# A change to a kernel

A Trainium2 kernel in raw Bass. Each change is traced through the code before it is run; then its result is given, and at the end why.

## The inputs

The reference program's inputs, by name, type and shape:

~~~text
x: float32 [4, 32, 32, 768]
L0_conv_Wqkv: float32 [768, 2304]
L0_conv_Wproj: float32 [768, 768]
L0_conv_bproj: float32 [768]
L0_conv_rel_pos_h: float32 [63, 64]
L0_conv_rel_pos_w: float32 [63, 64]
L1_conv_qkv_w: float32 [768, 2304]
L1_conv_qkv_b: float32 [2304]
L1_conv_proj_w: float32 [768, 768]
L1_conv_proj_b: float32 [768]
L1_conv_rel_pos_h: float32 [95, 64]
L1_conv_rel_pos_w: float32 [95, 64]
~~~

## The kernel

This version passes the check below. Parts that the changes do not touch are left out, as marked.

~~~python
from contextlib import ExitStack
import concourse.bass as bass
from concourse import mybir
F32 = mybir.dt.float32
F32R = mybir.dt.float32r
ALU = mybir.AluOpType
ACT = mybir.ActivationFunctionType
AX_X = mybir.AxisListType.X
P = 128
LAYERS, B, HW, C = 2, 4, 32, 768
S = HW * HW
HEADS, HD = 12, 64
PAIRS = HEADS // 2
CT = C // P
TT = S // P
GROUPS = 32
HALF = 512
WC = 256
QKV_CHUNKS, PROJ_CHUNKS = 3 * C // WC, C // WC
CHUNKS = QKV_CHUNKS + PROJ_CHUNKS
OFFS = 2 * HW - 1
SCALE = HD ** -0.5
EPS = 1e-5
STEPS = 8
# ... lines 25 to 31 stand in the diff
    with ExitStack() as ctx:
        def sb(name, shape, dt=F32):
            return ctx.enter_context(nc.sbuf_tensor(name, shape, dt))
        def sem(name):
            return ctx.enter_context(nc.semaphore(name))
        sums_dram = nc.dram_tensor("sums_scratch", (LAYERS * B, HEADS, S), F32, kind="Internal").ap()
        recips_dram = nc.dram_tensor("recips_scratch", (LAYERS * B, HEADS, S), F32, kind="Internal").ap()
        qa = [sb("q_even", [P, CT, S]), sb("q_odd", [P, CT, S])]
        xT = qa[0]
        attn = qa[0]
        k32 = sb("k32", [P, CT, S])
        recip = k32
        v32 = sb("v32", [P, TT, C])
        resid = v32
# ... lines 46 to 48 left out
        xin = qa[1][:, :, :].rearrange("p m s -> p (m s)").rearrange("p (t c) -> p t c", t=TT)
        sumrow = sb("sumrow", [P, S])
        codes = sb("codes", [P, S])
# ... lines 52 to 59 left out
        gstat = sb("gstat", [GROUPS, 4])
        cmean = sb("cmean", [P, CT])
        crstd = sb("crstd", [P, CT])
        dev = sb("dev", [P, CT])
# ... lines 64 to 70 stand in the diff
                  sumrow[:, :].rearrange("p (a n) -> p a n", n=P)]
        def windows(e, kind, first, count):
            base = tab[own[e], kind, first:first + 1]
            return bass.AP(tensor=base.tensor, offset=base.offset, ap=[list(base.ap[0]), [1, count], [1, HW]])
        R = sb("R", [P, 18 * S], F32R)
        def rtile(i):
            return R[:, i * S:(i + 1) * S]
        Qh, Kh, Ql, Q3, K3 = ([rtile(7 * e + i) for e in range(2)] for i in range(5))
        V1, V0 = ([rtile(7 * e + i).rearrange("p (t m) -> p t m", t=TT) for e in range(2)] for i in (5, 6))
        Ph = [rtile(14), rtile(15)]
        Pl = [rtile(16), rtile(17)]
        xh = [rtile(3 + 2 * k) for k in range(CT)]
        xl = [rtile(4 + 2 * k) for k in range(CT)]
        def wsplit(slot, low):
            o = (0 if slot else 15 * S) + low * CT * WC
            return R[:, o:o + CT * WC].rearrange("p (k n) -> p k n", k=CT)
        own = [slice(0, HD), slice(HD, P)]
        other = [slice(HD, P), slice(0, HD)]
        first_other = [HD, 0]
        ps = ctx.enter_context(nc.psum_tensor("ps", [P, 8, HALF], F32))
        def D(i):
            return ps[:, 2 * i:2 * i + 2, :].rearrange("p a n -> p (a n)")
# ... lines 93 to 95 left out
        x_loaded = sem("x_loaded")
        resid_loaded = sem("resid_loaded")
        copied = sem("copied")
        w_loaded = [sem("w_loaded0"), sem("w_loaded1")]
        primed = sem("primed")
        gate = sem("gate")
# ... lines 102 to 110 left out
        xn_ready = sem("xn_ready")
        xh_ready = sem("xh_ready")
        xs_ready = sem("xs_ready")
        wh_ready = sem("wh_ready")
        ws_ready = sem("ws_ready")
# ... lines 116 to 118 left out
        rel_done = sem("rel_done")
        rel_act = sem("rel_act")
# ... lines 121 to 127 stand in the diff
        low_ready = sem("low_ready")
        v1_ready = sem("v1_ready")
        v0_ready = sem("v0_ready")
        max_done = sem("max_done")
        max_taken = sem("max_taken")
        row_done = sem("row_done")
        row_ready = sem("row_ready")
        sc_done = sem("sc_done")
        probs_ready = sem("probs_ready")
        lo_ready = sem("lo_ready")
        pv_done = sem("pv_done")
        out_taken = sem("out_taken")
        sum_taken = sem("sum_taken")
        sum_stored = [sem("sum_stored0"), sem("sum_stored1")]
        rs_loaded = sem("rs_loaded")
        rs_ready = sem("rs_ready")
        rs_stored = sem("rs_stored")
# ... lines 145 to 151 stand in the diff
        stored = sem("stored")
        block = ctx.enter_context(nc.Block())
        def rel_out(op, ps, dst, r, base, on_act):
# ... lines 155 to 165 left out
        def _(sp):
# ... lines 167 to 178 left out
            with sp.Fori(0, LAYERS * B) as lb:
# ... lines 180 to 190 left out
                with sp.Fori(0, PAIRS - 1) as p:
                    for e in range(2):
                        sp.wait_ge(sum_taken, 2 * (2 * (PAIRS * lb + p) + e) + 4)
                        sp.sem_inc(gate, 1)
# ... lines 195 to 227 stand in the diff
            sp.sem_inc(gate, 1)
        @block.tensor
        def _(pe):
            def three(out, a, b, first, last):
# ... lines 232 to 264 stand in the diff
                pe.matmul(ps[0:TT, 4, 0:P], nmax[:, e, :], idt[:, :], start=True, stop=True).then_inc(row_done, 1)
            def scores(e, n, u, s, i, guarded=True):
                if i == 0 and u == 0:
                    pe.wait_ge(low_ready, 2 * (n + 1))
# ... lines 269 to 298 left out
            def pair(g, last_pair):
                for t in range(2 * STEPS):
# ... lines 301 to 304 left out
                    for what in ORDER[u]:
# ... lines 306 to 313 left out
                        elif what == "R":
                            max_row(1 - e, n + 1)
                        else:
# ... lines 317 to 325 stand in the diff
                    last = pe.transpose(D(2 + c % 2)[:, t * P:(t + 1) * P], xin[:, t, c * P:(c + 1) * P], idt[:, :])
                last.then_inc(tr_done, 1)
            def group_sums(n, value):
                if value == 0:
# ... lines 330 to 337 left out
            def group_spread(n, value):
                if value == 0:
                    pe.wait_ge(norm_dve, 7 * n + 1)
                else:
                    pe.wait_ge(norm_pool, n + 1)
                for c in range(CT):
                    last = pe.matmul(ps[:, 5 + 2 * value, c:c + 1], membt[:, c, :], gstat[:, 2 * value:2 * value + 1], start=True, stop=True)
# ... lines 345 to 362 stand in the diff
                    qk_tile(m)
                pe.wait_ge(mt_act, CT * (lb + 1))
# ... lines 365 to 367 left out
                for r in range(HW):
# ... lines 369 to 371 left out
                    for i in range(2):
# ... lines 373 to 378 left out
                        M = table.shape[-1]
                        last = pe.matmul(ps[0:M, r % 8, i * CT * HW:(i + 1) * CT * HW].rearrange("p (m w) -> p m w", m=CT),
                                         table, moving, start=True, stop=True)
                    last.then_inc(rel_done, 1)
                pe.wait_ge(rel_act, HW * (lb + 1))
                pe.wait_ge(rel_dve, HW * (lb + 1))
                for m in range(CT, 2 * CT):
# ... lines 386 to 438 stand in the diff
                return act.activation(out, in_, ACT.Copy)
            def w_high(n, j):
                act.wait_ge(w_loaded[j % 2], 16 * (CHUNKS // 2 * n + j // 2 + 1))
                copy(wsplit(j % 2, 0), wraw[:, j % 2, :, :]).then_inc(wh_ready, 1)
            def x_out(n, c):
                act.wait_ge(tr_done, CT * n + c + 1)
                copy(xT[:, c, :], D(2 + c % 2)).then_inc(xt_ready, 1)
# ... lines 446 to 449 left out
            def split_v(e, pr):
                copy(V1[e][:, :, own[e]], v32[:, :, bass.ds(pr * P + e * HD, HD)]).then_inc(v1_ready, 1)
            def exps(u, s):
                act.wait_ge(sc_done, s + 1)
                act.wait_ge(lo_ready, s + 1)
                act.activation(p32[:, u % 2, :], D(u % 2), ACT.Exp).then_inc(probs_ready, 1)
                act.wait_ge(pv_done, s + 1)
                act.activation(Ph[u % 2], D(u % 2), ACT.Exp).then_inc(probs_ready, 1)
            def out_half(e, pr, s, half):
# ... lines 459 to 467 stand in the diff
                    e, u = t // STEPS, t % STEPS
# ... lines 469 to 475 stand in the diff
                        split_v(1 - e, p + e)
                    if u == ROW_AT and not last_pair:
                        act.wait_ge(sc_done, STEPS * (n + 1))
                        key_high(e, p + 1)
# ... lines 480 to 502 stand in the diff
                for e, at_row, at_col in ((0, 64, 96), (1, 0, 32)):
                    for dst, at, first in ((by_row, at_row, 0), (by_col[0], at_col, 0), (by_col[1], at_col, 24)):
                        kind, count = int(dst is not by_row), dst.shape[1]
                        copy(dst[own[e], :, at:at + HW], windows(e, kind, first, count)).then_inc(tab_ready, 1)
# ... lines 507 to 513 left out
                for r in range(HW):
                    act.wait_ge(rel_done, HW * lb + r + 1)
                    rel_out(act.activation, ps, qa[1], r, 0, True).then_inc(rel_act, 1)
# ... lines 517 to 558 stand in the diff
                dve.tensor_tensor(Pl[u % 2], p32[:, u % 2, :], Ph[u % 2], ALU.subtract).then_inc(lo_ready, 1)
            def query_high(e, pr):
                dve.tensor_copy(Qh[e], qa[e][:, bass.ds(pr, 1), :].rearrange("p a s -> p (a s)")).then_inc(qh_ready, 1)
            def row(e, n):
                dve.wait_ge(row_done, n + 1)
                r = first_other[e]
                dve.tensor_tensor(Q3[e][r:r + TT, :].rearrange("p (t q) -> p t q", t=TT),
                                  ps[0:TT, 4:5, 0:P].to_broadcast([TT, TT, P]),
                                  codes[0:TT, :].rearrange("p (t q) -> p t q", t=TT), ALU.mult).then_inc(row_ready, 1)
            def sum_half(e, g, s, half):
                dve.wait_ge(pv_done, s + 3)
                if half == 0:
# ... lines 571 to 595 stand in the diff
                        dve.wait_ge(sc_done, STEPS * (n + 1))
                        query_high(e, p + 1)
                    ahead = 2 if u > ROW_AT else 1
# ... lines 599 to 621 stand in the diff
                    dve.bn_stats(stats[:, c, 6 * half:6 * half + 6], xT[:, c, half * HALF:(half + 1) * HALF]).then_inc(stat_ready, 1)
            def x_aggregate(n):
                dve.wait_ge(stat_ready, 2 * CT * (n + 1))
                dve.sem_inc(gate, 1)
                for c in range(CT):
                    dve.bn_aggr(mv[:, c, :], stats[:, c, :]).then_inc(aggr_ready, 1)
# ... lines 628 to 642 left out
            def normalise(n):
                dve.wait_ge(norm_pe, 4 * n + 4)
                dve.tensor_copy(crstd[:, :], ps[:, 7, 0:CT]).then_inc(norm_dve, 1)
                dve.wait_ge(norm_dve, 7 * (n + 1))
# ... lines 647 to 654 stand in the diff
            for c in range(CT):
                x_stats(0, c)
            x_aggregate(0)
            means_in(0)
# ... lines 659 to 668 stand in the diff
                    if m == 0:
                        dve.wait_ge(xs_ready, CT * (lb + 1))
# ... lines 671 to 676 left out
                for m in range(CT):
                    dve.wait_ge(mt_done, 2 * CT * lb + CT + m + 1)
                    dve.tensor_scalar(k32[:, m, :], D((CT + m) % 4), qkb[:, CT + m:CT + m + 1], SCALE,
# ... lines 680 to 743 stand in the diff
            pool.memset(gstat[:, 3:4], -0.5).then_inc(primed, 1)
            pool.wait_ge(primed, 1)
            def w_low(lb, j):
                pool.wait_ge(wh_ready, CHUNKS * lb + j + 1)
                pool.tensor_tensor(wsplit(j % 2, 1), wraw[:, j % 2, :, :], wsplit(j % 2, 0), ALU.subtract).then_inc(ws_ready, 1)
            def split_qk(e, pr, n, v_tiles=None):
                pool.wait_ge(qh_ready, n + 1)
                pool.tensor_tensor(Ql[e], qa[e][:, bass.ds(pr, 1), :].rearrange("p a s -> p (a s)"), Qh[e],
# ... lines 752 to 758 stand in the diff
                pool.wait_ge(low_ready, 2 * (n + 1))
                pool.sem_inc(gate, 1)
            def split_v(e, pr, n):
                pool.wait_ge(v1_ready, n + 1)
                pool.tensor_tensor(V0[e][:, :, own[e]], v32[:, :, bass.ds(pr * P + e * HD, HD)], V1[e][:, :, own[e]],
                                   ALU.subtract).then_inc(v0_ready, 1)
            def inverse_deviation(n):
                pool.wait_ge(norm_dve, 7 * n + 6)
# ... lines 767 to 797 stand in the diff
           L1_conv_qkv_w, L1_conv_qkv_b, L1_conv_proj_w, L1_conv_proj_b, L1_conv_rel_pos_h, L1_conv_rel_pos_w):
# ... lines 799 to 830 left out
    out = nc.dram_tensor("state", ((LAYERS + 1) * B, S, C), F32, kind="ExternalOutput").ap()
# ... lines 832 to 834 left out
~~~

## The check

Each version is built for the chip and then run in the instruction-level simulator with its race detector on. The run must end, and the outputs must be finite and agree with the reference within bounds. A version can fail by a data race, a semaphore race, a deadlock, NaN or inf, wrong values, a read of memory that it has not written, or a refusal by the build. The simulator fills memory that was never written with NaN and refuses most reads of bytes that still belong to an earlier tile.

## Change 1, to the kernel above

~~~diff
--- before.py
+++ after.py
@@ -25,7 +25,8 @@
 AHEAD = 2
 ORDER = ["SSV2V", "SSV3V", "SS4VV", "S5SVV", "6SSVV7", "SSVRV", "VVSS0", "SSVV1"]
 TAKES = [[2], [3], [4], [5, 6], [7], [], [0], [1]]
-EARLY = HEADS - 2
+RECIPS = 2 * 16 * (PAIRS - 1) + 16
+V_PLACE = (0, 1, 2, 3, 0, 3)
 ROW_AT = 5
 def two_layers(nc, x, wqkv, wproj, qk_bias, v_bias, proj_bias, rel, code, ident, member, member_t,
                state):
@@ -64,7 +65,7 @@
         dev2 = sb("dev2", [P, CT])
         cvar = sb("cvar", [P, CT])
         nmax = sb("nmax", [P, 2, TT])
-        rs = sb("rs", [P, EARLY * S // P])
+        rs = sb("rs", [P, 2 * S // P])
         k32_flat = k32[:, :, :].rearrange("p m s -> p (m s)")
         by_row = k32_flat[:, 0:HW * 96].rearrange("p (a n) -> p a n", n=96)
         by_col = [k32_flat[:, HW * 96:].rearrange("p (a n) -> p a n", n=P),
@@ -121,7 +122,9 @@
         rel_dve = sem("rel_dve")
         v_done = sem("v_done")
         v_evac = sem("v_evac")
+        code_ready = sem("code_ready")
         fill_dve = sem("fill_dve")
+        fill_done = sem("fill_done")
         qh_ready = sem("qh_ready")
         kh_ready = sem("kh_ready")
         q3_ready = sem("q3_ready")
@@ -145,7 +148,10 @@
         recip_loaded = sem("recip_loaded")
         an_ready = sem("an_ready")
         ah_ready = sem("ah_ready")
-        as_ready = sem("as_ready")
+        al_pool = sem("al_pool")
+        al_dve = sem("al_dve")
+        v_dead = sem("v_dead")
+        y_dead = sem("y_dead")
         xb_ready = sem("xb_ready")
         y_done = sem("y_done")
         y_evac = sem("y_evac")
@@ -195,33 +201,36 @@
                         r = first_other[e]
                         sp.dma_start(sums_dram[bass.ds(lb, 1), bass.ds(2 * p + e, 1), :].rearrange("a h s -> (a h) s"),
                                      sumrow[r:r + 1, :]).then_inc(sum_stored[e], 16)
-                for e in range(2):
-                    sp.wait_ge(sum_stored[e], 16 * (PAIRS - 1) * (lb + 1) + 16)
+                    for e in range(2):
+                        sp.wait_ge(sum_stored[e], 16 * ((PAIRS - e) * lb + p) + 32)
+                        sp.sem_inc(gate, 1)
+                    sp.dma_start(rs[:, :], sums_dram[bass.ds(lb, 1), bass.ds(2 * p, 2)].rearrange("a h s -> (a h s)").rearrange("(p n) -> p n", p=P)).then_inc(rs_loaded, 16)
+                    sp.wait_ge(rs_ready, PAIRS * lb + p + 1)
                     sp.sem_inc(gate, 1)
-                sp.dma_start(rs[:, :], sums_dram[bass.ds(lb, 1), 0:EARLY].rearrange("a h s -> (a h s)").rearrange("(p n) -> p n", p=P)).then_inc(rs_loaded, 16)
-                sp.wait_ge(v0_ready, HEADS * (lb + 1))
+                    sp.dma_start(recips_dram[bass.ds(lb, 1), bass.ds(2 * p, 2)].rearrange("a h s -> (a h s)").rearrange("(p n) -> p n", p=P), rs[:, :]).then_inc(rs_stored, 16)
+                    sp.wait_ge(rs_stored, 16 * (PAIRS * lb + p + 1))
+                    sp.sem_inc(gate, 1)
+                    for e in range(2):
+                        src = recips_dram[bass.ds(lb, 1), bass.ds(2 * p + e, 1), :].rearrange("a h s -> (a h) s").to_broadcast([HD, S])
+                        sp.dma_start(recip[own[e], bass.ds(p, 1), :].rearrange("p a s -> p (a s)"), src).then_inc(recip_loaded, 16)
+                h = HEADS - 2
+                sp.wait_ge(sum_taken, 2 * (HEADS * lb + h) + 4)
                 sp.sem_inc(gate, 1)
-                sp.wait_ge(copied, 16)
+                sp.dma_start(sums_dram[bass.ds(lb, 1), h], sumrow[HD:HD + 1, :]).then_inc(sum_stored[0], 16)
+                sp.wait_ge(sum_stored[0], 16 * PAIRS * (lb + 1) + 16)
                 sp.sem_inc(gate, 1)
-                sp.dma_start(resid[:, :, :], state[bass.ds(lb, 1)].rearrange("a (t p) c -> p (a t) c", p=P)).then_inc(resid_loaded, 16)
-                sp.wait_ge(rs_ready, lb + 1)
+                sp.dma_start(rs[:, 0:S // P], sums_dram[bass.ds(lb, 1), h].rearrange("a s -> (a s)").rearrange("(p n) -> p n", p=P)).then_inc(rs_loaded, 16)
+                sp.wait_ge(rs_ready, PAIRS * (lb + 1))
                 sp.sem_inc(gate, 1)
-                sp.dma_start(recips_dram[bass.ds(lb, 1), 0:EARLY].rearrange("a h s -> (a h s)").rearrange("(p n) -> p n", p=P), rs[:, :]).then_inc(rs_stored, 16)
-                sp.wait_ge(rs_stored, 16 * (lb + 1))
+                sp.dma_start(recips_dram[bass.ds(lb, 1), h].rearrange("a s -> (a s)").rearrange("(p n) -> p n", p=P), rs[:, 0:S // P]).then_inc(rs_stored, 16)
+                sp.wait_ge(rs_stored, 16 * PAIRS * (lb + 1))
                 sp.sem_inc(gate, 1)
-                sp.wait_ge(low_ready, 2 * HEADS * (lb + 1))
-                sp.sem_inc(gate, 1)
-                for e in range(2):
-                    src = recips_dram[bass.ds(lb, 1), 0:EARLY].rearrange("a (p e) s -> a e p s", e=2)[:, e].to_broadcast([HD, PAIRS - 1, S])
-                    sp.dma_start(recip[own[e], 0:PAIRS - 1, :], src).then_inc(recip_loaded, 16)
-                sp.wait_ge(q3_ready, HEADS * (lb + 1))
-                sp.sem_inc(gate, 1)
-                sp.dma_start(xin, state[bass.ds(lb + 1, 1)].rearrange("a (t p) c -> p (a t) c", p=P)).then_inc(x_loaded, 16)
+                sp.dma_start(sumrow[own[0], :], recips_dram[bass.ds(lb, 1), h].to_broadcast([HD, S])).then_inc(recip_loaded, 16)
                 load_chunk(lb, layer, QKV_CHUNKS + 2)
                 following = (lb + 1) % (LAYERS * B) // B
                 load_chunk(lb + 1, following, 0)
                 load_chunk(lb + 1, following, 1)
-                sp.wait_ge(y_evac, CT * (lb + 1) + 1)
+                sp.wait_ge(y_evac, CT * (lb + 1) + 2)
                 sp.sem_inc(gate, 1)
                 sp.dma_start(state[bass.ds(lb + B, 1)].rearrange("a (t p) c -> p (a t) c", p=P), resid[:, :, :]).then_inc(stored, 16)
             sp.wait_ge(stored, 16 * LAYERS * B + 16)
@@ -232,33 +241,37 @@
                 pe.matmul(out, a[0], b[0], start=first, stop=False)
                 pe.matmul(out, a[0], b[1], start=False, stop=False)
                 return pe.matmul(out, a[1], b[0], start=False, stop=last)
-            def transposed_weights_tile(slot, m, dst, first_image_tile=None):
+            def transposed_weights_tile(slot, m, dst, image):
                 cols = slice(m * P, (m + 1) * P)
                 for half in range(2):
                     toks = slice(half * HALF, (half + 1) * HALF)
                     for k in range(CT):
-                        if first_image_tile is not None and half == 0:
-                            pe.wait_ge(xs_ready, CT * first_image_tile + k + 1)
+                        if image is not None and half == 0:
+                            pe.wait_ge(xs_ready, CT * image + k + 1)
                         last = three(dst[:, toks], (wsplit(slot, 0)[:, k, cols], wsplit(slot, 1)[:, k, cols]),
                                      (xh[k][:, toks], xl[k][:, toks]), k == 0, k == CT - 1)
                 return last
-            def token_tile(slot, t, dst):
-                toks = slice(t * P, (t + 1) * P)
-                for k in range(CT):
-                    last = three(dst, (xh[k][:, toks], xl[k][:, toks]),
-                                 (wsplit(slot, 0)[:, k, :], wsplit(slot, 1)[:, k, :]), k == 0, k == CT - 1)
+            def token_group(slot, half, k, dst):
+                for i in range(4):
+                    toks = slice((4 * half + i) * P, (4 * half + i + 1) * P)
+                    last = three(dst[:, i * WC:(i + 1) * WC], (xh[k][:, toks], xl[k][:, toks]),
+                                 (wsplit(slot, 0)[:, k, :], wsplit(slot, 1)[:, k, :]),
+                                 k == 0 and i % 2 == 0, k == CT - 1 and i % 2 == 1)
                 return last
-            def max_tile(e, n, j, guarded=True):
+            def max_tile(e, n, j, first=False):
                 if j == 0:
                     pe.wait_ge(qh_ready, n + 1)
                     pe.wait_ge(kh_ready, n + 1)
-                    if guarded:
+                    if not first:
                         pe.wait_ge(row_ready, n)
-                else:
+                elif not first:
                     pe.wait_ge(max_taken, STEPS * n + j)
+                elif j >= 2:
+                    pe.wait_ge(max_taken, STEPS * n + j - 1)
+                dst = D(1) if first and j % 2 else D(2)
                 for half in range(2):
                     ks = slice(half * HALF, (half + 1) * HALF)
-                    last = pe.matmul(D(2)[:, ks], Qh[e][:, j * P:(j + 1) * P], Kh[e][:, ks], start=True, stop=True)
+                    last = pe.matmul(dst[:, ks], Qh[e][:, j * P:(j + 1) * P], Kh[e][:, ks], start=True, stop=True)
                 last.then_inc(max_done, 1)
             def max_row(e, n):
                 pe.wait_ge(max_taken, STEPS * (n + 1))
@@ -317,9 +330,12 @@
                             max_tile((e + ahead) % 2, n + ahead, int(what))
                         if what in parts:
                             parts[what] += 1
-            def transposes(n, c):
+            def transposes(n, c, after_attention=True):
                 if c == 0:
                     pe.wait_ge(x_loaded, 16 * (n + 1))
+                if c == 1 and after_attention:
+                    pe.wait_ge(out_taken, 2 * HEADS * n + 2)
+                    pe.wait_ge(sum_taken, 2 * HEADS * n + 2)
                 if c >= 2:
                     pe.wait_ge(xt_ready, CT * n + c - 1)
                 for t in range(TT):
@@ -345,18 +361,19 @@
                 last.then_inc(norm_pe, 1)
             pe.wait_ge(consts, 64)
             for c in range(CT):
-                transposes(0, c)
+                transposes(0, c, after_attention=False)
             for value in range(2):
                 group_sums(0, value)
                 group_spread(0, value)
             with pe.Fori(0, LAYERS * B) as lb:
-                pe.wait_ge(y_evac, CT * lb + 1)
                 def qk_tile(m):
                     if m % 2 == 0:
                         pe.wait_ge(ws_ready, CHUNKS * lb + m // 2 + 3)
                     last = transposed_weights_tile(m // 2 % 2, m % 2, D(m % 4), lb if m == 0 else None)
                     last.then_inc(mt_done, 1)
                 for m in range(CT):
+                    if m < 2:
+                        pe.wait_ge(y_evac, CT * lb + m + 1)
                     if m >= 4:
                         pe.wait_ge(mt_act, CT * lb + m - 3)
                         pe.wait_ge(mt_dve, 3 * CT * lb + 2 * (m - 3))
@@ -386,53 +403,65 @@
                     if m >= CT + 4:
                         pe.wait_ge(mt_dve, 3 * CT * lb + 2 * CT + m - CT - 3)
                     qk_tile(m)
+                n0 = HEADS * lb
                 pe.wait_ge(mt_dve, 3 * CT * (lb + 1))
-                for j in range(2 * CT // 2, QKV_CHUNKS):
+                for j in range(CT, QKV_CHUNKS):
                     pe.wait_ge(ws_ready, CHUNKS * lb + j + 3)
-                    for t in range(TT):
-                        d = 2 * (j - CT) + t // 4
-                        if d >= 4 and t % 4 == 0:
-                            pe.wait_ge(v_evac, CT * lb + d - 3)
-                        last = token_tile(j % 2, t, D(d % 4)[:, t % 4 * WC:(t % 4 + 1) * WC])
-                        if t % 4 == 3:
+                    for half in range(2):
+                        d = 2 * (j - CT) + half
+                        if d >= 4:
+                            pe.wait_ge(v_evac, CT * lb + (1 if d == 4 else 4))
+                        for k in range(CT):
+                            last = token_group(j % 2, half, k, D(V_PLACE[d]))
+                            if d == 5:
+                                last.then_inc(v_dead, 1)
+                            if d == 4 and k < 4:
+                                if k == 0:
+                                    pe.wait_ge(v_evac, CT * lb + 3)
+                                max_tile(0, n0, 2 * k, first=True)
+                                max_tile(0, n0, 2 * k + 1, first=True)
+                            if d == 5 and k == 1:
+                                max_row(0, n0)
+                        if d < 5:
                             last.then_inc(v_done, 1)
-                        if j == QKV_CHUNKS - 1:
-                            if t == 0:
-                                pe.wait_ge(v_evac, CT * lb + 3)
-                            max_tile(0, HEADS * lb, t, guarded=False)
-                n0 = HEADS * lb
-                max_row(0, n0)
-                pe.wait_ge(v_evac, CT * (lb + 1))
-                pe.wait_ge(fill_dve, 8 * lb + 2)
+                pe.wait_ge(fill_dve, 4 * lb + 2)
                 for u in range(AHEAD):
                     for i in range(2):
                         scores(0, n0, u, None, i, guarded=False)
                 for j in range(2):
                     max_tile(1, n0 + 1, j)
+                pe.wait_ge(v_evac, CT * (lb + 1))
+                pe.sem_inc(gate, 1)
                 with pe.Fori(0, PAIRS - 1) as p:
                     pair(PAIRS * lb + p, False)
                 pair(PAIRS * lb + PAIRS - 1, True)
-                pe.wait_ge(as_ready, CT * (lb + 1))
                 pe.wait_ge(probs_ready, 4 * STEPS * PAIRS * (lb + 1))
-                pe.wait_ge(out_taken, 2 * HEADS * (lb + 1) + 2)
-                pe.wait_ge(sum_taken, 2 * HEADS * (lb + 1) + 2)
                 n = lb + 1
-                between = {(0, 1): lambda: transposes(n, 0), (0, 3): lambda: transposes(n, 1),
-                           (0, 5): lambda: transposes(n, 2), (0, 7): lambda: transposes(n, 3),
-                           (1, 1): lambda: transposes(n, 4), (1, 3): lambda: transposes(n, 5),
-                           (1, 5): lambda: group_sums(n, 0), (1, 7): lambda: group_spread(n, 0),
-                           (2, 1): lambda: group_sums(n, 1), (2, 4): lambda: group_spread(n, 1)}
-                for j in range(PROJ_CHUNKS):
-                    pe.wait_ge(ws_ready, CHUNKS * lb + QKV_CHUNKS + j + 3)
-                    for t in range(TT):
-                        d = 2 * j + t // 4
-                        if d >= 2 and t % 4 == 0:
-                            pe.wait_ge(y_evac, CT * lb + d)
-                        last = token_tile((QKV_CHUNKS + j) % 2, t, D(d % 2)[:, t % 4 * WC:(t % 4 + 1) * WC])
-                        if t % 4 == 3:
+                between = {(0, 1): lambda: transposes(n, 0), (0, 5): lambda: transposes(n, 1),
+                           (1, 1): lambda: transposes(n, 2), (1, 3): lambda: transposes(n, 3),
+                           (1, 5): lambda: transposes(n, 4), (2, 1): lambda: transposes(n, 5),
+                           (2, 4): lambda: group_sums(n, 0), (3, 0): lambda: group_spread(n, 0),
+                           (3, 2): lambda: group_sums(n, 1), (3, 5): lambda: group_spread(n, 1)}
+                for d in range(CT):
+                    j, half = QKV_CHUNKS + d // 2, d % 2
+                    if half == 0:
+                        pe.wait_ge(ws_ready, CHUNKS * lb + j + 3)
+                    if d >= 2:
+                        pe.wait_ge(y_evac, CT * lb + d + 1)
+                    for k in range(CT):
+                        if d == 0 and k == 0:
+                            pe.wait_ge(al_pool, 2 * (lb + 1))
+                        if d == 0 and k >= 2:
+                            pe.wait_ge(al_dve, 5 * lb + k - 1)
+                        if d == 1 and k == CT - 1:
+                            pe.wait_ge(al_dve, 5 * (lb + 1))
+                        last = token_group(j % 2, half, k, D(half))
+                        if d == CT - 1:
+                            last.then_inc(y_dead, 1)
+                        elif k == CT - 1:
                             last.then_inc(y_done, 1)
-                        if (j, t) in between:
-                            between[j, t]()
+                        if (d, k) in between:
+                            between[d, k]()
         @block.scalar
         def _(act):
             def copy(out, in_):
@@ -459,9 +488,11 @@
                 act.wait_ge(pv_done, s + 3)
                 copy(attn[own[e], bass.ds(pr, 1), half * HALF:(half + 1) * HALF].rearrange("p a s -> p (a s)"),
                      ps[own[e], 6 + half, :]).then_inc(out_taken, 1)
-            def attn_high(lb, c):
-                act.wait_ge(an_ready, CT * lb + c + 1)
-                copy(xh[c], attn[:, c, :]).then_inc(ah_ready, 1)
+            def attn_high(c, toks=slice(None)):
+                copy(xh[c][:, toks], attn[:, c, toks]).then_inc(ah_ready, 1)
+            def x_high(n, k):
+                act.wait_ge(xn_ready, CT * n + k + 1)
+                copy(xh[k], xT[:, k, :]).then_inc(xh_ready, 1)
             def pair(lb, p, last_pair):
                 g = PAIRS * lb + p
                 for t in range(2 * STEPS):
@@ -469,7 +500,7 @@
                     n, s = 2 * g + e, 2 * STEPS * g + t
                     if not (last_pair and t + AHEAD >= 2 * STEPS):
                         exps((t + AHEAD) % STEPS, s + AHEAD)
-                    if u % 4 == 3 and not last_pair:
+                    if u % 4 == 3 and not (last_pair and e == 1):
                         out_half(e, p, s, u // 4)
                     if u == 1 and not (last_pair and e == 1):
                         act.wait_ge(pv_done, STEPS * n + 2)
@@ -480,23 +511,33 @@
                     if u == 2 and not (last_pair and e == 1):
                         act.wait_ge(sc_done, STEPS * n)
                         query_copy(1 - e, p + e)
-                    if last_pair and t == 8:
-                        act.wait_ge(sc_done, STEPS * n)
+                    if last_pair and t == 3:
+                        act.wait_ge(q3_ready, HEADS * (lb + 1))
+                        act.wait_ge(low_ready, 2 * HEADS * (lb + 1))
+                        act.wait_ge(copied, 16)
+                        act.dma_start(xin, state[bass.ds(lb + 1, 1)].rearrange("a (t p) c -> p (a t) c", p=P)).then_inc(x_loaded, 16)
+                        act.wait_ge(v0_ready, HEADS * (lb + 1))
+                        act.dma_start(resid[:, :, :], state[bass.ds(lb, 1)].rearrange("a (t p) c -> p (a t) c", p=P)).then_inc(resid_loaded, 16)
+                    if last_pair and t == 7:
+                        act.wait_ge(sc_done, STEPS * (n + 1))
+                        act.wait_ge(an_ready, PAIRS * lb + 4)
+                        attn_high(0)
                         w_high(lb, QKV_CHUNKS)
-                    if last_pair and t in (12, 13):
+                    if last_pair and t == 9:
                         act.wait_ge(pv_done, STEPS * n + 2)
-                        attn_high(lb, t - 12)
+                        attn_high(1)
                     if last_pair and t in (14, 15):
                         act.wait_ge(sc_done, STEPS * (n + 1))
-                        attn_high(lb, t - 12)
+                        if t == 15:
+                            act.wait_ge(an_ready, PAIRS * lb + 5)
+                        attn_high(t - 12)
             for c in range(CT):
                 x_out(0, c)
             w_high(0, 0)
+            for k in range(CT):
+                x_high(0, k)
             with act.Fori(0, LAYERS * B) as lb:
-                act.wait_ge(y_done, CT * lb + 1)
-                for c in range(CT):
-                    act.wait_ge(xn_ready, CT * lb + c + 1)
-                    copy(xh[c], xT[:, c, :]).then_inc(xh_ready, 1)
+                act.wait_ge(y_dead, CT * lb + 1)
                 w_high(lb, 1)
                 act.wait_ge(small, 32 * (lb + 1))
                 act.wait_ge(tab_zero, 2 * (lb + 1))
@@ -517,42 +558,51 @@
                 for m in range(CT + 1, 2 * CT, 2):
                     act.wait_ge(mt_done, 2 * CT * lb + m + 1)
                     w_high(lb, m // 2 + 2)
-                act.wait_ge(v_done, CT * lb + 2)
+                act.wait_ge(v_done, 5 * lb + 2)
                 w_high(lb, QKV_CHUNKS - 1)
-                act.wait_ge(v_done, CT * lb + 4)
+                act.wait_ge(v_done, 5 * lb + 4)
                 copy(Kh[0][other[0], :], codes[HD:P, :])
                 key_high(0, 0)
-                act.wait_ge(v_done, CT * (lb + 1))
+                act.wait_ge(v_dead, CT * lb + 1)
                 query_copy(0, 0)
-                act.wait_ge(v_evac, CT * (lb + 1))
+                act.wait_ge(v_dead, CT * lb + 2)
                 split_v(0, 0)
-                copy(Kh[1][other[1], :], codes[HD:P, :])
+                act.wait_ge(code_ready, lb + 1)
                 key_high(1, 0)
                 exps(0, 2 * STEPS * PAIRS * lb)
                 exps(1, 2 * STEPS * PAIRS * lb + 1)
                 with act.Fori(0, PAIRS - 1) as p:
                     pair(lb, p, False)
                 pair(lb, PAIRS - 1, True)
+                attn_high(4)
                 act.wait_ge(pv_done, 2 * STEPS * PAIRS * (lb + 1) + 2)
-                attn_high(lb, 4)
+                act.wait_ge(an_ready, PAIRS * (lb + 1))
+                act.wait_ge(out_taken, 2 * HEADS * (lb + 1) + 1)
+                attn_high(5, slice(0, HALF))
                 w_high(lb, QKV_CHUNKS + 1)
-                attn_high(lb, 5)
-                for c in range(4):
+                act.wait_ge(out_taken, 2 * HEADS * (lb + 1) + 2)
+                attn_high(5, slice(HALF, S))
+                act.wait_ge(al_pool, 2 * (lb + 1))
+                x_out(lb + 1, 0)
+                act.wait_ge(al_dve, 5 * (lb + 1))
+                for c in range(1, 5):
                     x_out(lb + 1, c)
-                act.wait_ge(y_done, CT * lb + 3)
+                act.wait_ge(y_done, 5 * lb + 2)
                 w_high(lb, QKV_CHUNKS + 2)
-                for c in range(4, CT):
-                    x_out(lb + 1, c)
-                act.wait_ge(y_done, CT * lb + 5)
+                x_out(lb + 1, 5)
+                act.wait_ge(y_done, 5 * lb + 4)
                 w_high(lb + 1, 0)
+                for k in range(CT):
+                    act.wait_ge(y_dead, CT * lb + k + 2)
+                    x_high(lb + 1, k)
         @block.vector
         def _(dve):
             for ring, free in ((ws_ready, 2), (lo_ready, 2), (pv_done, 2), (out_taken, 2), (sum_taken, 2),
-                               (y_done, 1), (y_evac, 1), (stored, 16), (sum_stored[0], 16), (sum_stored[1], 16)):
+                               (y_dead, 1), (y_evac, 2), (stored, 16), (sum_stored[0], 16), (sum_stored[1], 16)):
                 dve.sem_inc(ring, free)
-            def max_take(e, n, j):
+            def max_take(e, n, j, first=False):
                 dve.wait_ge(max_done, STEPS * n + j + 1)
-                dve.tensor_reduce(nmax[:, e, j:j + 1], D(2), AX_X, ALU.max, negate=True).then_inc(max_taken, 1)
+                dve.tensor_reduce(nmax[:, e, j:j + 1], D(1) if first and j % 2 else D(2), AX_X, ALU.max, negate=True).then_inc(max_taken, 1)
             def low(u, s):
                 dve.wait_ge(probs_ready, 2 * (s + 1))
                 dve.wait_ge(pv_done, s + 1)
@@ -571,25 +621,31 @@
                     dve.wait_ge(sum_stored[e], 16 * g + 16)
                 r = first_other[e]
                 dve.tensor_copy(sumrow[r:r + 1, half * HALF:(half + 1) * HALF], ps[r:r + 1, 6 + half, :]).then_inc(sum_taken, 1)
-            def norm_half(e, lb, s, half):
+            def invert_row(lb, a, b, last=False):
+                e = 1
+                half = a // HALF
+                inverse = dve.reciprocal(sumrow[own[e], a:b], ps[other[e], 6 + half, a - half * HALF:b - half * HALF])
+                if last:
+                    inverse.then_inc(sum_taken, 1)
+            def norm_half(lb, half):
+                e = 1
                 cols = slice(half * HALF, (half + 1) * HALF)
-                dve.wait_ge(pv_done, s + 3)
-                for row_of in range(2):
-                    dve.wait_ge(sum_stored[row_of], 16 * (PAIRS - 1) * (lb + 1) + 16)
-                dve.reciprocal(sumrow[own[e], cols], ps[other[e], 6 + half, :]).then_inc(sum_taken, 1)
-                dve.wait_ge(sum_taken, 2 * HEADS * lb + 2 * (HEADS - 2 + e) + half + 3)
+                dve.wait_ge(sum_taken, 2 * HEADS * (lb + 1) + half + 1)
                 dve.tensor_tensor(attn[own[e], PAIRS - 1, cols], ps[own[e], 6 + half, :], sumrow[own[e], cols],
                                   ALU.mult).then_inc(out_taken, 1)
-            def attn_norm(lb, c):
-                dve.tensor_tensor(attn[:, c, :], attn[:, c, :], recip[:, c, :], ALU.mult).then_inc(an_ready, 1)
-            def attn_low(lb, c):
-                dve.wait_ge(ah_ready, CT * lb + c + 1)
-                dve.tensor_tensor(xl[c], attn[:, c, :], xh[c], ALU.subtract).then_inc(as_ready, 1)
-            def pair(lb, p, last_pair):
+            def attn_low(lb, c, count, toks=slice(None)):
+                dve.wait_ge(ah_ready, 7 * lb + count)
+                dve.tensor_tensor(xl[c][:, toks], attn[:, c, toks], xh[c][:, toks], ALU.subtract).then_inc(al_dve, 1)
+            def recips(lb, count, cols):
+                dve.wait_ge(rs_loaded, 16 * (PAIRS * lb + count))
+                dve.reciprocal(rs[:, cols], rs[:, cols]).then_inc(rs_ready, 1)
+            def pair(lb, p, last_pair, first_pair=False):
                 g = PAIRS * lb + p
                 for t in range(2 * STEPS):
                     e, u = t // STEPS, t % STEPS
                     n, s = 2 * g + e, 2 * STEPS * g + t
+                    if u == ROW_AT and e == 0 and first_pair:
+                        dve.wait_ge(fill_done, 4 * lb + 1)
                     if u == ROW_AT and not (last_pair and e == 1):
                         row(1 - e, n + 1)
                     if u == ROW_AT and not last_pair:
@@ -599,23 +655,27 @@
                     if not (last_pair and e + ahead > 1):
                         for j in TAKES[u]:
                             max_take((e + ahead) % 2, n + ahead, j)
-                    if u == 6 and not last_pair:
-                        sum_half(e, (PAIRS - 1) * lb + p, s - 3, 0)
+                    if last_pair and t in (12, 13):
+                        if t == 12:
+                            dve.wait_ge(pv_done, s + 2)
+                            dve.wait_ge(sum_stored[0], 16 * PAIRS * (lb + 1) + 16)
+                        for i in range(2):
+                            a = (2 * (t - 12) + i) * HALF // 4
+                            invert_row(lb, a, a + HALF // 4, last=a + HALF // 4 == HALF)
+                    if u == 6 and not (last_pair and e == 1):
+                        sum_half(e, (PAIRS - e) * lb + p, s - 3, 0)
                     if not (last_pair and t + AHEAD >= 2 * STEPS):
                         low((t + AHEAD) % STEPS, s + AHEAD)
-                    if u == 7 and not last_pair:
-                        sum_half(e, (PAIRS - 1) * lb + p, s, 1)
-                    if last_pair and t == 5:
-                        dve.wait_ge(rs_loaded, 16 * (lb + 1))
-                        dve.reciprocal(rs[:, :], rs[:, :]).then_inc(rs_ready, 1)
-                    if last_pair and t >= 11:
-                        if t == 11:
-                            dve.wait_ge(recip_loaded, 32 * (lb + 1))
-                        attn_norm(lb, t - 11)
-                    if last_pair and t in (14, 15):
-                        attn_low(lb, t - 14)
-                    if last_pair and u % 4 == 3:
-                        norm_half(e, lb, s, u // 4)
+                    if u == 7 and not (last_pair and e == 1):
+                        sum_half(e, (PAIRS - e) * lb + p, s, 1)
+                    if t == 4 and not first_pair:
+                        recips(lb, p, slice(None))
+                    if last_pair and t == 11:
+                        recips(lb, PAIRS, slice(0, S // P))
+                    if last_pair and t == 14:
+                        norm_half(lb, 0)
+                    if last_pair and t == 15:
+                        attn_low(lb, 2, 3)
             def x_stats(n, c):
                 dve.wait_ge(xt_ready, CT * n + c + 1)
                 for half in range(2):
@@ -647,8 +707,14 @@
                 for c in range(CT):
                     dve.tensor_scalar(xT[:, c, :], xT[:, c, :], cmean[:, c:c + 1], crstd[:, c:c + 1],
                                       ALU.subtract, ALU.mult).then_inc(xn_ready, 1)
+            def x_low(n, k):
+                dve.wait_ge(xh_ready, CT * n + k + 1)
+                dve.tensor_tensor(xl[k], xT[:, k, :], xh[k], ALU.subtract).then_inc(xs_ready, 1)
             def y_out(lb, d):
-                dve.wait_ge(y_done, CT * lb + d + 2)
+                if d < CT - 1:
+                    dve.wait_ge(y_done, (CT - 1) * lb + d + 1)
+                else:
+                    dve.wait_ge(y_dead, CT * (lb + 1) + 1)
                 t0, cols = d % 2 * 4, slice(d // 2 * WC, (d // 2 + 1) * WC)
                 out = resid[:, t0:t0 + 4, cols]
                 dve.tensor_tensor(out, D(d % 2).rearrange("p (t n) -> p t n", t=4), out, ALU.add).then_inc(y_evac, 1)
@@ -659,10 +725,9 @@
             deviations(0)
             variances_in(0)
             normalise(0)
+            for k in range(CT):
+                x_low(0, k)
             with dve.Fori(0, LAYERS * B) as lb:
-                for c in range(CT):
-                    dve.wait_ge(xh_ready, CT * lb + c + 1)
-                    dve.tensor_tensor(xl[c], xT[:, c, :], xh[c], ALU.subtract).then_inc(xs_ready, 1)
                 dve.wait_ge(small, 32 * (lb + 1))
                 for m in range(CT):
                     dve.wait_ge(mt_act, CT * lb + m + 1)
@@ -680,64 +745,72 @@
                                       ALU.add, ALU.mult).then_inc(mt_dve, 1)
                 dve.wait_ge(rowb_loaded, 32 * lb + 16)
                 def v_out(d):
-                    dve.wait_ge(v_done, CT * lb + d + 1)
+                    if d < CT - 1:
+                        dve.wait_ge(v_done, (CT - 1) * lb + d + 1)
+                    else:
+                        dve.wait_ge(v_dead, CT * (lb + 1))
                     t0, cols = d % 2 * 4, slice(d // 2 * WC, (d // 2 + 1) * WC)
                     bias = rowb[:, cols].rearrange("p (a n) -> p a n", a=1).to_broadcast([P, 4, WC])
-                    dve.tensor_tensor(v32[:, t0:t0 + 4, cols], D(d % 4).rearrange("p (t n) -> p t n", t=4), bias,
+                    dve.tensor_tensor(v32[:, t0:t0 + 4, cols], D(V_PLACE[d]).rearrange("p (t n) -> p t n", t=4), bias,
                                       ALU.add).then_inc(v_evac, 1)
-                for d in range(4):
+                for d in range(3):
                     v_out(d)
+                dve.wait_ge(v_done, 5 * lb + 4)
                 query_high(0, 0)
-                for half in range(2):
-                    for j in range(4):
-                        max_take(0, HEADS * lb, 4 * half + j)
-                    if half == 0:
-                        v_out(4)
-                dve.wait_ge(v_done, CT * (lb + 1))
+                v_out(3)
+                n0 = HEADS * lb
+                for j in range(TT):
+                    max_take(0, n0, j, first=True)
+                v_out(4)
                 def fill(tile, value):
                     dve.memset(tile.bitcast(F32), value).then_inc(fill_dve, 1)
+                dve.wait_ge(v_dead, CT * lb + 1)
                 fill(Q3[0][other[0], :], 0.0)
+                dve.wait_ge(fill_dve, 4 * lb + 1)
+                row(0, n0)
                 fill(K3[0][other[0], :], 1.0)
-                dve.wait_ge(fill_dve, 8 * lb + 1)
-                row(0, HEADS * lb)
-                v_out(5)
-                query_high(1, 0)
+                dve.wait_ge(v_dead, CT * lb + 2)
                 fill(V1[0][:, :, other[0]], 1.0)
                 fill(V0[0][:, :, other[0]], 0.0)
-                fill(Q3[1][other[1], :], 0.0)
-                fill(K3[1][other[1], :], 1.0)
-                fill(V1[1][:, :, other[1]], 1.0)
-                fill(V0[1][:, :, other[1]], 0.0)
-                for u in range(AHEAD):
-                    low(u, 2 * STEPS * PAIRS * lb + u)
-                for j in range(2):
-                    max_take(1, HEADS * lb + 1, j)
-                with dve.Fori(0, PAIRS - 1) as p:
-                    pair(lb, p, False)
+                dve.wait_ge(v_dead, CT * lb + 3)
+                dve.tensor_copy(Kh[1][other[1], :], codes[HD:P, :]).then_inc(code_ready, 1)
+                query_high(1, 0)
+                v_out(5)
+                max_take(1, n0 + 1, 0)
+                low(0, 2 * STEPS * PAIRS * lb)
+                max_take(1, n0 + 1, 1)
+                low(1, 2 * STEPS * PAIRS * lb + 1)
+                pair(lb, 0, False, first_pair=True)
+                with dve.Fori(0, PAIRS - 2) as i:
+                    pair(lb, i + 1, False)
                 pair(lb, PAIRS - 1, True)
-                for c in range(2, CT):
-                    if c == CT - 1:
-                        dve.wait_ge(out_taken, 2 * HEADS * (lb + 1) + 2)
-                        dve.sem_inc(an_ready, 1)
-                    attn_low(lb, c)
+                attn_low(lb, 3, 4)
+                dve.wait_ge(pv_done, 2 * STEPS * PAIRS * (lb + 1) + 2)
+                attn_low(lb, 4, 5)
+                attn_low(lb, 5, 6, slice(0, HALF))
+                invert_row(lb, HALF, S, last=True)
+                norm_half(lb, 1)
                 n = lb + 1
+                attn_low(lb, 5, 7, slice(HALF, S))
+                x_stats(n, 0)
+                dve.wait_ge(xb_ready, TT // 2 * (2 * lb + 1))
+                y_out(lb, 0)
+                for c in range(1, 4):
+                    x_stats(n, c)
                 dve.wait_ge(xb_ready, TT * (lb + 1))
-                x_stats(n, 0)
-                y_out(lb, 0)
-                x_stats(n, 1)
-                x_stats(n, 2)
                 y_out(lb, 1)
-                x_stats(n, 3)
-                x_stats(n, 4)
+                for c in range(4, CT):
+                    x_stats(n, c)
+                x_aggregate(n)
                 y_out(lb, 2)
-                x_stats(n, 5)
-                x_aggregate(n)
                 means_in(n)
-                y_out(lb, 3)
                 deviations(n)
                 variances_in(n)
+                y_out(lb, 3)
+                normalise(n)
                 y_out(lb, 4)
-                normalise(n)
+                for k in range(CT):
+                    x_low(n, k)
                 y_out(lb, 5)
         @block.gpsimd
         def _(pool):
@@ -752,7 +825,7 @@
                                    ALU.subtract).then_inc(low_ready, 1)
                 pool.wait_ge(kh_ready, n + 1)
                 if v_tiles is not None:
-                    pool.wait_ge(v_done, v_tiles)
+                    pool.wait_ge(v_dead, v_tiles)
                 pool.wait_ge(low_ready, 2 * n + 1)
                 pool.tensor_tensor(K3[e][own[e], :], k32[own[e], bass.ds(pr, 1), :].rearrange("p a s -> p (a s)"),
                                    Kh[e][own[e], :], ALU.subtract).then_inc(low_ready, 1)
@@ -767,31 +840,60 @@
                 pool.tensor_tensor(gstat[:, 2:3], gstat[:, 1:2], gstat[:, 3:4], ALU.pow).then_inc(norm_pool, 1)
                 pool.wait_ge(norm_pool, n + 1)
                 pool.sem_inc(gate, 1)
+            def fill(tile, value):
+                pool.memset(tile.bitcast(F32), value).then_inc(fill_done, 1)
+            def normalise(lb, p):
+                pool.wait_ge(recip_loaded, RECIPS * lb + 32 * (p + 1))
+                pool.wait_ge(out_taken, 2 * HEADS * lb + 4 * (p + 1) + 2)
+                tile = attn[:, bass.ds(p, 1), :].rearrange("p a s -> p (a s)")
+                pool.tensor_tensor(tile, tile, recip[:, bass.ds(p, 1), :].rearrange("p a s -> p (a s)"), ALU.mult).then_inc(an_ready, 1)
+            def attn_low(lb, c):
+                pool.wait_ge(ah_ready, 7 * lb + c + 1)
+                pool.tensor_tensor(xl[c], attn[:, c, :], xh[c], ALU.subtract).then_inc(al_pool, 1)
+            def splits(lb, p, previous):
+                for e in range(2):
+                    n = HEADS * lb + 2 * p + e
+                    split_v(1 - e, p + e, n + 1)
+                    split_qk(e, p + 1, n + 2)
+                    if previous is not None and e == 0:
+                        normalise(lb, previous)
             w_low(0, 0)
             inverse_deviation(0)
             with pool.Fori(0, LAYERS * B) as lb:
-                pool.wait_ge(y_done, CT * lb + 1)
+                pool.wait_ge(y_dead, CT * lb + 1)
                 pool.sem_inc(gate, 1)
                 pool.memset(k32_flat, 0.0).then_inc(tab_zero, 1)
                 pool.memset(sumrow[:, :], 0.0).then_inc(tab_zero, 1)
                 for j in range(1, QKV_CHUNKS):
                     w_low(lb, j)
                 n0 = HEADS * lb
-                split_qk(0, 0, n0, CT * (lb + 1))
+                split_qk(0, 0, n0, CT * lb + 1)
                 split_v(0, 0, n0)
+                pool.wait_ge(v_dead, CT * (lb + 1))
+                pool.sem_inc(gate, 1)
+                fill(Q3[1][other[1], :], 0.0)
+                fill(K3[1][other[1], :], 1.0)
                 split_qk(1, 0, n0 + 1)
-                with pool.Fori(0, PAIRS - 1) as p:
-                    for e in range(2):
-                        n = n0 + 2 * p + e
-                        split_v(1 - e, p + e, n + 1)
-                        split_qk(e, p + 1, n + 2)
+                fill(V1[1][:, :, other[1]], 1.0)
+                fill(V0[1][:, :, other[1]], 0.0)
+                splits(lb, 0, None)
+                with pool.Fori(0, PAIRS - 2) as i:
+                    splits(lb, i + 1, i)
                 split_v(1, PAIRS - 1, n0 + HEADS - 1)
+                normalise(lb, PAIRS - 2)
+                for c in range(2):
+                    attn_low(lb, c)
+                w_low(lb, QKV_CHUNKS)
+                pool.wait_ge(recip_loaded, RECIPS * (lb + 1))
+                pool.wait_ge(out_taken, 2 * HEADS * (lb + 1))
+                tile = attn[own[0], PAIRS - 1, :]
+                pool.tensor_tensor(tile, tile, sumrow[own[0], :], ALU.mult).then_inc(an_ready, 1)
                 pool.wait_ge(resid_loaded, 16 * (lb + 1))
                 pool.wait_ge(rowb_loaded, 32 * (lb + 1))
                 for t in range(TT):
                     pool.tensor_tensor(resid[:, t, :], resid[:, t, :], rowb[:, :], ALU.add).then_inc(xb_ready, 1)
-                for j in range(QKV_CHUNKS, CHUNKS):
-                    w_low(lb, j)
+                w_low(lb, QKV_CHUNKS + 1)
+                w_low(lb, QKV_CHUNKS + 2)
                 inverse_deviation(lb + 1)
                 w_low(lb + 1, 0)
 def kernel(x, L0_conv_Wqkv, L0_conv_Wproj, L0_conv_bproj, L0_conv_rel_pos_h, L0_conv_rel_pos_w,
~~~

### Trace

1. Hunks in order.
- Constants: `EARLY` goes; `RECIPS` = 2·16·5+16 = 176; `V_PLACE` is added.
- `rs` becomes [P,16].
- New semaphores: code_ready, fill_done, al_pool, al_dve, v_dead, y_dead.
- SP: a reciprocal round trip per pair, and one more for head 10 through sumrow.
- PE: `token_group` replaces `token_tile`; the first maxima use D(1) and D(2); the between-table is new.
- ACT: issues the xin and resid DMAs; attn_high moves; x_high moves to the image's end.
- DVE: invert_row, norm_half, recips, x_low and the y_out order change.
- Pool: fills, normalise, attn_low, and the last product with sumrow.

2. Are the sum_stored counts right? Both start at 16. Ring 0 gains six stores per image, ring 1 five. SP waits `16 * ((PAIRS - e) * lb + p) + 32`: for lb=0, p=0 that is 32, one store plus the free 16. For lb=1, p=0, e=1 it is 112 = 16+80+16. Head 10 waits 16·6·(lb+1)+16. `sum_half` uses 16g+16 with g = (PAIRS-e)·lb+p. These agree.

3. rs: SP loads pair p, and DVE inverts it in pair p+1 at t=4, waiting rs_loaded 16(6lb+p), where p is already the next pair. Pair 5 inverts pair 4 at t=4 and head 10 at t=11, columns 0:8. rs_ready totals six. SP waits for rs_stored before it loads rs again, so rs has one user at a time.

4. Does recip, an alias of k32, overwrite live keys? Chunk p is loaded after pair p's sums. Those follow its scores, which waited `low_ready`. Chunk p of k32 is dead.

5. V phase. D(0) is reused at d=4 after v_evac+1, and D(3) at d=5 after v_evac+4. Maxima on D(1) and D(2) wait v_evac+3, and tile j≥2 waits max_taken j-1. In `token_group` two 256-column groups share a bank. Only i%2==0 at k=0 starts, so the odd group finds clear bits and overwrites, as the Trainium skill's PSUM page describes. The columns are disjoint.

6. R reuse after v_dead. Q3[0] and K3[0] are tiles 3 and 4 (x0): wait +1. V1[0] and V0[0] are 5 and 6: +2. Qh[1] and Kh[1] are 7 and 8: +3 before the code copy. Pool fills tiles 10 to 13 after all six. The row for head 1 waits fill_done 4lb+1. ACT's split_v no longer waits for v_evac, but v_dead+2 comes from PE matmuls after PE's wait for v_evac+4, which covers columns 0:256.

7. Does PE reuse D(0) for scores before v_out(4) has read it? `fill_dve, 4 * lb + 2` is incremented by the K3 fill, later on DVE than v_out(4). ScalarE and VectorE queues are strict FIFO by the skill's PSUM page; the release rests on the later instruction's completion.

8. Tail of attention. attn_high(0) at t=7 waits for all scores of head 10 and writes tile 3. w_high(9) writes slot 1, tiles 0 to 1.5. attn_high(1) at t=9 waits for head 10's PV. Tiles 7 and 9 wait for head 11's scores; tile 13 waits for its last PV. ah_ready counts seven, al_pool two, al_dve five. PE at d=0, k=5 waits al_dve 5lb+4, the first token half only, and at d=1, k=5 for all five.

9. Is there a cycle in the projection? y_out(2) needs y_done 5lb+3, given at (2,5). `group_sums(n, 0)` sits at (2,4). Its wait line is left out. x_aggregate precedes y_out(2), while means_in follows it; group_spread needs norm_dve 7n+1. If group_sums waits only on aggregates, all proceeds: the spread is at (3,0), after y_done 3. The 7n+1 wait on the spread suggests that means_in takes the sums' result, so the sums need aggregates only. y_out(3) needs (3,5)'s increment, which comes before the spread there. D=2 to 5 wait y_evac for y_out(0) to y_out(3).

10. Does ACT at t=3 stall Pool or itself? It waits q3_ready from its own t=2, low_ready from Pool's splits(4), and v0_ready from split_v(1,5), whose v1_ready ACT gave at t=1. Pool's normalise(3) needs DVE at pair 4, t=4. No cycle. xin is free then, since its last query reads are done.

11. Now recip_loaded, the one semaphore for all broadcast loads. Pool waits `RECIPS * lb + 32 * (p + 1)`. Take lb=0. Pairs 0 to 4 give 32 each: 32, 64, 96, 128, 160. Head 10's DMA into `sumrow[own[0], :]` gives 16 more: 176. SP never waits for recip_loaded itself. Can a later DMA's increments meet an earlier wait?

12. Middle trip, p=1. Pair 1's broadcasts are issued after DVE's recips in pair 2, t=4. DVE gets there after pv_done of head 4, which needs split_v(0,2). Pool issues that in splits(1, previous 0), after normalise(0), which waited for 32. So pair 0's loads are complete before pair 1's are issued. The same holds up to pair 4 against normalise(3).

13. Last trip. Pool runs `split_v(1, PAIRS - 1, ...)` first and `normalise(lb, PAIRS - 2)` after it, waiting for 160. Head 10's broadcast needs sum_taken for head 10, sum_stored[0], rs_ready 6 (DVE at t=11) and rs_stored. DVE at t=11 depends on pv_done of head 11, whose v0_ready is given before normalise(4). ACT at t=7 waits an_ready only for +4, normalise(3). The +5 wait is at t=15, too late to order anything at t=11. rs_stored for pair 4 precedes its broadcasts and says nothing of their completion.

14. So pair 4's two broadcasts and head 10's broadcast can be in flight together on recip_loaded. With one pair-4 DMA incomplete, 128+16+16 from head 10's load meets 160, and Pool reads recip chunk 4 too early. Both are issued on SP, but the Trainium skill's DMA page says completion is not FIFO per issuing engine, and warns of exactly two DMAs in flight sharing one semaphore. sum_stored and w_loaded are each split in two; recip_loaded is not.

15. Remaining places. out_taken has two incrementing engines, but DVE's norm_half follows PV of head 11, after ACT's head 10 takes. sumrow row 0 was stored before the broadcast, and row 64 is waited for through sum_stored[0]. x_high waits y_dead 6lb+k+2, the matmul of chunk k. invert_row and norm_half have one PSUM input each.

16. Forecast: data values would normally be right, since several microseconds separate the loads. The unordered increments at recip_loaded 160 should be reported as a semaphore race in the first image. Doubt remains over how the detector treats DMAs of one queue, and over the unseen group_sums wait.

Verdict before the run: it fails with a semaphore race (chance of passing: 36 in 100).

### Result

The version passed the check.

## Why change 1 passed

A near version failed with a data race:

~~~text
RaceCondition: Single-core race (core 0)
READ(R) without proper synchronization with prior op WRITE(R) which is DVE instruction #104, but this READ is only synchronized with DVE instructions through #103.
Prior Instruction I-4108 : DVE Memset out=[dt.float32@R_set+1183744:[[18432, 64], [1, 1024]]] mode=Const constant=1065353216  update:S[fill_dve]++1
Current Instruction I-1590 :  PE Matmult wait:S[row_ready]>=R[PE_tmp_1408] out=[dt.float32@ps_set:[[4096, 128], [1, 512]]] in=[dt.float32r@R_set+3072:[[18432, 128], [1, 512]], dt.float32r@R_set+4096:[[18432, 128], [1, 128]]] start_tensor_calc=True stop_tensor_calc=False tile_size=(128, 128) tile_position=(0, 0) 
~~~

From that version to this one:

~~~diff
--- before.py
+++ after.py
@@ -425,4 +425,5 @@
                         if d < 5:
                             last.then_inc(v_done, 1)
+                pe.wait_ge(fill_dve, 4 * lb + 2)
                 for u in range(AHEAD):
                     for i in range(2):
@@ -785,7 +786,7 @@
                 pair(lb, PAIRS - 1, True)
                 attn_low(lb, 3, 4)
+                dve.wait_ge(pv_done, 2 * STEPS * PAIRS * (lb + 1) + 2)
                 attn_low(lb, 4, 5)
                 attn_low(lb, 5, 6, slice(0, HALF))
-                dve.wait_ge(pv_done, 2 * STEPS * PAIRS * (lb + 1) + 2)
                 invert_row(lb, HALF, S, last=True)
                 norm_half(lb, 1)
~~~

The version holds at the start of head 0's scores. DVE runs `fill(Q3[0][other[0], :], 0.0)`, `row(0, n0)`, then `fill(K3[0][other[0], :], 1.0)`. So `row_ready` is raised before the fill of K3[0], and cannot vouch for it. PE's first scores read both Q3[0] and K3[0].

The line that keeps this right is `pe.wait_ge(fill_dve, 4 * lb + 2)`. An image has four DVE fills, and K3[0] is the second, so the count names that fill in every image.

The near version lacks the line. The second hunk of the diff moves a `pv_done` wait ahead of `attn_low(lb, 4, 5)`, which writes tile 12, V1[1]; the message does not concern it. The message names both sides. DVE instruction #104, the Memset I-4108 with constant 1065353216 (1.0 in fp32), writes the other half of tile 4, K3[0]. PE Matmult I-1590 reads tiles 3 and 4, holding only a wait on `row_ready`, and is synchronized through #103; that instruction is likely the row product.

The deciding rule comes from the message: a semaphore raised by one DVE instruction orders nothing that DVE issues later. The skill's picture of engines as independent streams joined by semaphores agrees. This simulator pass does not settle the chip.

The trace in hindsight. Step 14 went wrong. It forecast a race on `recip_loaded` because "128+16+16 from head 10's load meets 160". Step 13 listed `rs_stored` among the needs of head 10's broadcast, but weighed only pair 4's `rs_stored` as an ordering. Before head 10's broadcast, SP also stores head 10's reciprocals and waits `sp.wait_ge(rs_stored, 16 * PAIRS * (lb + 1))`. That store is issued after pair 4's broadcasts. Both of its sides are laid out as 128 rows of eight elements, so the DMA page's rule gives it all 16 engines. The same page says each engine's increment lands only after that engine's earlier writes, across its queues. Pair 4's data and increments have therefore landed before head 10's broadcast is issued. Nothing printed shows whether the checker reasons this way.

Step 7 quoted the `fill_dve` wait but tested it only against `v_out(4)` and D(0). It named the K3 fill as the source of the count, but never asked whether the first scores read what that fill writes; the order row, then K3 fill, was printed.

To carry over. When a constant fill is moved after the instruction whose semaphore releases a reader, check that the reader also waits for the fill. Before calling a shared DMA semaphore racy, look for a full wait on an intervening DMA of the same queue that uses all 16 engines.
